# A change to a kernel

A Trainium2 kernel in raw Bass. Each change is traced through the code before it is run; then its result is given, and at the end why.

## The inputs

From the reference program:

~~~python
kernel_name = 'mk_seq_preln_d1_jaxref_r8_ece8f1'
~~~

The reference program's inputs, by name, type and shape:

~~~text
L0_attn_x: float32 [8, 512, 128]
L0_attn_w_cq: float32 [128, 96]
L0_attn_g_qnorm: float32 [96]
L0_attn_w_dq_nope: float32 [96, 512]
L0_attn_w_dq_rope: float32 [96, 1024]
L0_attn_w_ckv: float32 [128, 32]
L0_attn_g_kvnorm: float32 [32]
L0_attn_w_dk_nope: float32 [32, 512]
L0_attn_w_dv: float32 [32, 512]
L0_attn_w_krope: float32 [128, 64]
L0_attn_w_imp: float32 [128, 1]
L0_attn_w_selk: float32 [128, 1536]
L0_attn_w_selv: float32 [128, 512]
L0_attn_w_wink: float32 [128, 1536]
L0_attn_w_winv: float32 [128, 512]
L0_attn_w_gate: float32 [128, 3]
L0_attn_w_proj: float32 [512, 128]
L0_ffn_Wr: float32 [128, 64]
L0_ffn_br: float32 [64]
L0_ffn_Wup: float32 [64, 128, 32]
L0_ffn_bup: float32 [64, 32]
L0_ffn_Wgate: float32 [64, 128, 32]
L0_ffn_bgate: float32 [64, 32]
L0_ffn_Wdown: float32 [64, 32, 128]
L0_ffn_bdown: float32 [64, 128]
~~~

## The kernel

This version passes the check below. Parts that the changes do not touch are left out, as marked.

~~~python
from contextlib import ExitStack
import numpy as np
import concourse.bass as bass
from concourse import mybir
F32 = mybir.dt.float32
BF16 = mybir.dt.bfloat16
I32 = mybir.dt.int32
ALU = mybir.AluOpType
ACT = mybir.ActivationFunctionType
AX = mybir.AxisListType
P = 128
B, T, C = 8, 512, 128
NH, NOPE, ROPE, VD = 16, 32, 64, 32
QL, KVL, KEEP = 96, 32, 32
CAT = QL + KVL + ROPE
HD = KVL + ROPE + NOPE
KD = ROPE + NOPE
HPG = 4
NG = NH // HPG
TT = T // P
NU = HPG * TT
EXPERTS, HID, GROUP, TOPK = 64, 32, 64, 16
NTOK = B * T
HALF = NTOK // 2
# ... lines 25 to 41 left out
RSQRT_MAGIC = float(0x5F3759DF)
SCORE_ROUNDS = [27, 23, 19, 15, 11, 7, 3, 0]
INDEX_ROUNDS = [9, 5, 1, 0]
CAND = 15
CONST = {}
_at = 0
for _name, _n in (("ident", P), ("mask", P), ("ropeC", TT * ROPE), ("ropeS", TT * ROPE), ("diag", HPG * VD),
# ... lines 49 to 52 left out
NCONST = _at
class Flag:
    def __init__(self, sem, per, base=0):
        self.sem, self.per, self.base = sem, per, base
    def at(self, it, n):
        return it * self.per + n + self.base
class Chain:
    def __init__(self, eng, flag, it):
        self.eng, self.flag, self.it, self.n = eng, flag, it, 0
# ... lines 62 to 67 left out
def build(nc, x, w_cat, w_imp, w_gate, g_q, g_kv, w_q, dqn_t, dkn_t, w_dv, w_wink, w_winv, w_selk, w_selv, w_proj,
          w_r, b_r, w_up, b_up, w_gt, b_gt, w_dn, b_dn, consts, bits, select, out):
    with ExitStack() as ctx:
        def sb(name, shape, dt=F32):
            return ctx.enter_context(nc.sbuf_tensor(name, shape, dt))
        def flag(name, per=1, base=0):
            return Flag(ctx.enter_context(nc.semaphore(name)), per, base)
        banks = ctx.enter_context(nc.psum_tensor("banks", [P, 8, 512], F32))
        def bank(i):
            return banks[:, i, :]
        xres = sb("xres", [P, B * TT, C])
        cst = sb("cst", [P, NCONST])
        cbits = sb("cbits", [P, len(SCORE_ROUNDS) * CAND], I32)
        identb = sb("identb", [P, P], BF16)
        maskb = sb("maskb", [P, P], BF16)
        wcat = sb("wcat", [P, CAT])
        wimp = sb("wimp", [P, 1])
        wgate = sb("wgate", [P, 3])
        gq = sb("gq", [QL, 2])
        k1s = sb("k1s", [P, 1])
        wr = sb("wr", [P, EXPERTS])
        brb = sb("brb", [P, EXPERTS])
        bup = sb("bup", [P, HT])
        bgt = sb("bgt", [P, HT])
        bdn = sb("bdn", [P, 2, C])
# ... lines 93 to 97 left out
        wq = part(QL, NH * HD)
        wink = part(P, NH * KD)
        winv = part(P, NH * VD)
        wselk = part(P, NH * KD)
        wselv = part(P, NH * VD)
        wdv = part(KVL, NH * VD)
# ... lines 104 to 114 left out
        k1 = sb("k1", [P, TT, HD])
# ... lines 116 to 128 left out
        qk = sb("qk", [P, 2, 2 * HPG, HD])
# ... lines 130 to 134 left out
        kstok = sb("kstok", [P, HPG, HD])
        ksraw = sb("ksraw", [KEEP, HPG, KD])
        ksT = sb("ksT", [P, HPG, KEEP])
        vsd = sb("vsd", [P, HPG * VD])
        p2 = sb("p2", [P, TT * HPG, KEEP])
        p2T = sb("p2T", [P, T])
# ... lines 141 to 173 left out
        dqn = pTo[:].rearrange("p a b c -> p (a b c)")[0:NOPE, 0:NH * QL]
        dkn = pTo[:].rearrange("p a b c -> p (a b c)")[0:NOPE, NH * QL:NH * (QL + KVL)]
# ... lines 176 to 194 left out
        siluT, gateT, hT = hid[:, 0:2], hid[:, 2:4], hid[:, 4:6]
        fblk = [p2T, xnT]
        frest = [p2[:].rearrange("p a b -> p (a b)"), attT[:]]
        fpart = prob[:, 0].rearrange("p a b -> p (a b)").bitcast(BF16)[:, 0:3 * T].rearrange("p (i c) -> p i c", i=3)
        fsel = prob[0:3 * SORT, 1].rearrange("p a b -> p (a b)").bitcast(BF16)\
            .rearrange("p (s g c) -> p s g c", s=2, g=EXPERTS // SORT)
        yout = [xn, sq]
        yrec = sb("yrec", [P, 2, TT])
        def K(name, rows=slice(0, P)):
# ... lines 204 to 210 stand in the diff
        xn_ready, pe_xnT, act_xnT = flag("xn_ready"), flag("pe_xnT"), flag("act_xnT")
        pe_cat, act_cat = flag("pe_cat", 2), flag("act_cat", 2)
        k1_ab, k1_ready = flag("k1_ab"), flag("k1_ready")
        roots_ready, nq_ready, k1_summed = flag("roots_ready"), flag("nq_ready"), flag("k1_summed")
        pe_nq, act_nq, pe_k1, act_k1, k1T_ready = (flag("pe_nq"), flag("act_nq"), flag("pe_k1"), flag("act_k1"),
                                                   flag("k1T_ready"))
        pe_imp, imp_read, key_row, pe_key, sel_ready = (flag("pe_imp"), flag("imp_read"), flag("key_row"),
                                                        flag("pe_key"), flag("sel_ready"))
# ... lines 219 to 224 left out
        pe_tq, act_tq, pe_tk, act_tk = flag("pe_tq", TT), flag("act_tq", TT), flag("pe_tk", TT), flag("act_tk", TT)
        pe_v3, act_v3, pe_v1, act_v1 = flag("pe_v3"), flag("act_v3"), flag("pe_v1"), flag("act_v1")
        pe_sel, act_sel, vsd_ready, ks_ab, ks_sum, pe_ksT, act_ksT = (
            flag("pe_sel"), flag("act_sel"), flag("vsd_ready"), flag("ks_ab"), flag("ks_sum"), flag("pe_ksT"),
            flag("act_ksT"))
        pe_s2T, act_s2T, pe_s2, s2_shift, act_e2, n2_ready, p2_ready, pe_t2, act_t2 = (
            flag("pe_s2T"), flag("act_s2T"), flag("pe_s2"), flag("s2_shift"), flag("act_e2"), flag("n2_ready"),
            flag("p2_ready"), flag("pe_t2"), flag("act_t2"))
        scored, maxed, weighed, rec_ready, normed, turned, pT_ready = (
            flag("scored", NU), flag("maxed", NU), flag("weighed", NU), flag("rec_ready", NU), flag("normed", NU),
            flag("turned", NU), flag("pT_ready", NU))
        summed, pe_osel, att_ready, pe_y, x_done = (flag("summed", TT), flag("pe_osel"), flag("att_ready"),
                                                    flag("pe_y"), flag("x_done"))
        dve_t = flag("dve_t", N_T)
        x2_ready, pe_x2T, act_x2T, spilled = flag("x2_ready"), flag("pe_x2T"), flag("act_x2T"), flag("spilled", 16)
        lg_read = flag("lg_read")
        pe_lg, lg_ready, act_lg, probs_ready = flag("pe_lg"), flag("lg_ready"), flag("act_lg"), flag("probs_ready")
        pe_runs, act_runs, presorted = flag("pe_runs"), flag("act_runs"), flag("presorted", len(PASSES), base=1)
        joined = flag("joined")
        score_kept, runs_kept, ld_runs = flag("score_kept", 16, base=16), flag("runs_kept", 16, base=16), flag("ld_runs")
        dve_r = flag("dve_r")
        cnt_ready, pe_cnt = flag("cnt_ready"), flag("pe_cnt")
        above_ready, above_counted, routed_ready = flag("above_ready"), flag("above_counted"), flag("routed_ready")
        fblk_ready, fpart_ready, fsplit, placed = (flag("fblk_ready", 2), flag("fpart_ready", 2), flag("fsplit", 8),
                                                   flag("placed", 2 * 6 * 16))
        pe_up, act_up, pe_gt, pe_f, gate_mul, h_ready, pe_dn = (
            flag("pe_up", 2 * HT), flag("act_up", 2 * HT), flag("pe_gt", 2 * HT), flag("pe_f", 2 * HT),
            flag("gate_mul", 2 * HT, base=1), flag("h_ready", 2 * HT), flag("pe_dn", 2 * HT, base=1))
        dve_e = flag("dve_e", 4)
# ... lines 254 to 265 stand in the diff
                         (wdn.rearrange("p (m c) -> p m c", m=HT), w_dn.rearrange("(m p) c -> p m c", p=P))]
        @block.sync
        def _(sp):
# ... lines 269 to 277 stand in the diff
                sp.dma_start(x2dram[tb], attT[:]).then_inc(spilled.sem, 16)
            sp.sem_inc(runs_kept.sem, runs_kept.base)
            sp.sem_inc(score_kept.sem, score_kept.base)
            with sp.Fori(1, B) as b:
                tb = b - 1
                spill(tb)
                sp.wait_ge(act_runs.sem, act_runs.at(tb, 1))
                sp.dma_start(score_dram[tb], probT[:]).then_inc(score_kept.sem, 16)
                sp.wait_ge(presorted.sem, presorted.at(tb, len(PASSES)))
                sp.dma_start(sorted_dram[tb], runs[1][:]).then_inc(runs_kept.sem, 16)
            sp.wait_ge(score_kept.sem, 16 * (B - 1) + score_kept.base)
            sp.wait_ge(runs_kept.sem, 16 * (B - 1) + runs_kept.base)
            sp.wait_ge(x_done.sem, B * NG)
            for kept, dst in ((score_dram, score), (sorted_dram, sortA)):
                for half, n in ((0, NBLK), (1, NBLK - 1)):
                    sp.dma_start(dst[half * EXPERTS:(half + 1) * EXPERTS, 0:n * T].rearrange("e (b c) -> e b c", c=T),
                                 kept[half * NBLK:half * NBLK + n].rearrange("b e c -> e b c"))\
                        .then_inc(ld_runs.sem, 16)
            spill(B - 1)
            sp.wait_ge(spilled.sem, 16 * B)
            sp.dma_start(x2nT.rearrange("p (b c) -> p b c", b=B), x2dram.rearrange("b p c -> p b c"))\
                .then_inc(ld_e.sem, 16)
            for dst, src in loads_experts:
                sp.dma_start(dst, src).then_inc(ld_e.sem, 16)
            def place(jj, half):
                for i in range(3):
                    if i < 2:
                        sp.wait_ge(fsplit.sem, fsplit.at(jj, half * 4 + 2 * i + 1))
                    else:
                        sp.wait_ge(fpart_ready.sem, fpart_ready.at(jj, half + 1))
                    for e in range(EXPERTS // SORT):
                        a = half * EXPERTS + e * SORT
                        sp.dma_start(fsel[i * SORT:(i + 1) * SORT, half, e], fpart[a:a + SORT, i])\
                            .then_inc(placed.sem, 16)
            def block_of(jj, last):
                for half in range(2):
                    if half == 0:
                        place(jj, 1)
                    elif not last:
                        place(jj + 1, 0)
                    sp.wait_ge(y_ready.sem, y_ready.at(jj, half + 1))
                    sp.dma_start(out.rearrange("(b t p) c -> b p t c", t=TT, p=P)[half * NBLK + jj],
                                 yout[half][:]).then_inc(stored.sem, 16)
            place(0, 0)
            with sp.Fori(0, NBLK - 1) as jj:
                block_of(jj, False)
            block_of(NBLK - 1, True)
# ... lines 325 to 335 stand in the diff
                pool.tensor_tensor(p, p, rec[:, u % 2].unsqueeze(2).to_broadcast([P, 2, span(u)]), ALU.mult)\
                    .then_inc(normed.sem, 1)
            def sum_heads(S, t):
                pool.wait_ge(rope_ab.sem, rope_ab.at(S, t + 1))
                pool.tensor_tensor(qk[:, t % 2, :, KVL:KVL + ROPE], ra[:], rb[:], ALU.add).then_inc(rope_sum.sem, 1)
            def sum_selected(S):
                pool.wait_ge(ks_ab.sem, ks_ab.at(S, 1))
                pool.tensor_tensor(kstok[0:KEEP, :, KVL:KVL + ROPE], ra[0:KEEP, 0:HPG], rb[0:KEEP, 0:HPG], ALU.add)\
                    .then_inc(ks_sum.sem, 1)
            def latents(pb):
                pool.wait_ge(roots_ready.sem, roots_ready.at(pb, 1))
                pool.tensor_tensor(pc[:, :, 0:QL], pc[:, :, 0:QL], st[:, 28:32].unsqueeze(2).to_broadcast([P, TT, QL]),
                                   ALU.mult).then_inc(nq_ready.sem, 1)
                pool.tensor_tensor(k1[:, :, 0:KVL], pc[:, :, QL:QL + KVL],
                                   st[:, 32:36].unsqueeze(2).to_broadcast([P, TT, KVL]), ALU.mult)\
                    .then_inc(k1_ready.sem, 1)
            def sum_shared(pb):
                pool.wait_ge(k1_ab.sem, k1_ab.at(pb, 1))
                pool.tensor_tensor(k1[:, :, KVL:KVL + ROPE], ra[:, 0:TT], rb[:, 0:TT], ALU.add)\
                    .then_inc(k1_summed.sem, 1)
            def normalise_selected(S):
                pool.wait_ge(n2_ready.sem, n2_ready.at(S, 1))
                pool.tensor_tensor(p2[:], p2[:], n2[:, 2].unsqueeze(2).to_broadcast([P, TT * HPG, KEEP]), ALU.mult)\
# ... lines 359 to 398 left out
            def block_of(jj, last):
                for half in range(2):
# ... lines 401 to 405 left out
                    pool.tensor_tensor(yout[half][:].rearrange("p t c -> p (t c)"),
                                       yout[half][:].rearrange("p t c -> p (t c)"),
                                       xres[:, bass.ds((half * NBLK + jj) * TT, TT), :].rearrange("p t c -> p (t c)"),
                                       ALU.add).then_inc(y_ready.sem, 1)
            pool.wait_ge(routed_ready.sem, 1)
            pool.tensor_copy(fblk[0][:], routed[:, 0:T]).then_inc(fblk_ready.sem, 1)
            pool.wait_ge(routed_ready.sem, 2)
            with pool.Fori(0, NBLK - 1) as jj:
                block_of(jj, False)
            block_of(NBLK - 1, True)
# ... lines 416 to 421 stand in the diff
            side = bank(7)
            def xnT_out(pb):
                act.wait_ge(pe_xnT.sem, pe_xnT.at(pb, 1))
                act.activation(xnT[:], bank(3), ACT.Copy).then_inc(act_xnT.sem, 1)
            def cat_out(pb, i):
                act.wait_ge(pe_cat.sem, pe_cat.at(pb, i + 1))
                src = side if i else bank(3)
                if i:
                    act.activation(gl[:, 0:3], src[:, 2 * CAT:2 * CAT + 3], ACT.Copy)
                act.activation(pc[:, 2 * i:2 * i + 2].rearrange("p t c -> p (t c)"), src[:, 0:2 * CAT], ACT.Copy)\
                    .then_inc(act_cat.sem, 1)
            def nq_out(pb):
                if isinstance(pb, int) and pb == 0:
                    act.wait_ge(gq_ready.sem, 1)
                act.wait_ge(pe_nq.sem, pe_nq.at(pb, 1))
                act.activation(nqT[:], side[0:QL, :], ACT.Copy, scale=gq[:, 1:2]).then_inc(act_nq.sem, 1)
            def k1_out(pb):
                act.wait_ge(pe_k1.sem, pe_k1.at(pb, 1))
                act.activation(k1n[:], side, ACT.Copy, scale=k1s[:]).then_inc(act_k1.sem, 1)
# ... lines 441 to 451 left out
            def q_out(S, t):
                act.wait_ge(pe_q.sem, pe_q.at(S, t + 1))
                act.activation(qk[:, t % 2, 0:HPG].rearrange("p h d -> p (h d)"), bank(1), ACT.Copy)\
                    .then_inc(act_q.sem, 1)
            def k_out(S, t):
                act.wait_ge(pe_k.sem, pe_k.at(S, t + 1))
                act.activation(qk[:, t % 2, HPG:, KVL:HD],
                               side[:, 0:HPG * KD].rearrange("p (h d) -> p h d", h=HPG), ACT.Copy)\
                    .then_inc(act_k.sem, 1)
            def tq_out(S, t, par):
                act.wait_ge(pe_tq.sem, pe_tq.at(S, t + 1))
                src = side if t == 3 else bank(1)
                act.activation(qT[:, par, :, t * P:(t + 1) * P], src.rearrange("p (h c) -> p h c", h=HPG), ACT.Copy)\
# ... lines 465 to 478 left out
            def sel_out(S):
                act.wait_ge(pe_sel.sem, pe_sel.at(S, 1))
                act.activation(ksraw[:].rearrange("p h d -> p (h d)"), side[0:KEEP, 0:HPG * KD], ACT.Copy)
                act.activation(kstok[0:KEEP, :, KVL + ROPE:HD],
                               side[0:KEEP, 0:HPG * KD].rearrange("p (h d) -> p h d", h=HPG)[:, :, ROPE:KD],
# ... lines 484 to 494 left out
            def t2_out(S):
                act.wait_ge(pe_t2.sem, pe_t2.at(S, 1))
                act.activation(p2T[:], side, ACT.Copy).then_inc(act_t2.sem, 1)
# ... lines 498 to 507 left out
            def att_out(it, tb=None):
                act.wait_ge(summed.sem, summed.at(it, TT))
                if tb is not None:
                    act.wait_ge(spilled.sem, spilled.at(tb, 16))
                act.activation(attT[:], bank(6), ACT.Copy).then_inc(att_ready.sem, 1)
# ... lines 513 to 515 left out
            def runs_out(tb, final=False):
                act.wait_ge(pe_runs.sem, pe_runs.at(tb, 1))
                act.wait_ge(presorted.sem, presorted.at(tb, 0))
                act.wait_ge(score_kept.sem, score_kept.at(tb, 0))
                for dst in [probT[:]] + [score[EXPERTS:P, (NBLK - 1) * T:]] * final:
                    dst = dst.rearrange("e (i s c) -> e i s c", s=2, c=P)
                    for s in range(2):
                        src = bank(3)[s * EXPERTS:(s + 1) * EXPERTS, 0:2 * P]
                        act.activation(dst[:, :, s], src.rearrange("e (i c) -> e i c", c=P), ACT.Copy)
# ... lines 525 to 584 left out
                        if g == 1 and not first and u == 1:
                            runs_out(b - 1)
                    if u == 3 and not (first and g == 0):
                        att_out(it - 1, b - 1 if g == 1 and not first else None)
            xnT_out(0)
            cat_out(0, 0)
            cat_out(0, 1)
            gate_exp(0)
            imp_out(0)
# ... lines 594 to 599 stand in the diff
                if t < TT - 1:
                    q_out(0, t + 1)
                    k_out(0, t + 1)
                tq_out(0, t, 0)
                tk_out(0, t, 0)
            v3_out(0, 0, 0)
            v1_out(0, 0)
            sel_out(0)
            ksT_out(0)
# ... lines 609 to 635 left out
        def _(pe):
            pe.sem_inc(pe_dn.sem, pe_dn.base)
            pe.wait_ge(ld_w.sem, 16 * len(loads))
            pe.wait_ge(cast_done.sem, 2)
            for h in range(NH):
                mm = pe.matmul(bank(0)[0:QL, h * KVL:(h + 1) * KVL], dqn[:, h * QL:(h + 1) * QL],
                               dkn[:, h * KVL:(h + 1) * KVL], start=True, stop=True)
# ... lines 643 to 647 left out
            def xnT_in(pb):
                pe.wait_ge(xn_ready.sem, xn_ready.at(pb, 1))
                for t in range(TT):
                    mm = pe.transpose(side_c[:, tile(t)], xn[:, t], ident)
                mm.then_inc(pe_xnT.sem, 1)
            def cat_in(pb, i):
                dst = side if i else side_c
                for t in range(2):
                    mm = pe.matmul(dst[:, t * CAT:(t + 1) * CAT], xnT[:, tile(2 * i + t)], wcat[:],
                                   start=True, stop=True)
                if i:
                    pe.wait_ge(xsb_ready.sem, xsb_ready.at(pb, 1))
                    mm = pe.matmul(dst[:, 2 * CAT:2 * CAT + 3], xsb[:], wgate[:], start=True, stop=True)
                mm.then_inc(pe_cat.sem, 1)
            def imp_in(pb):
                pe.matmul(side[0:1, :], wimp[:], xnT[:], start=True, stop=True).then_inc(pe_imp.sem, 1)
            def nq_in(pb):
                pe.wait_ge(nq_ready.sem, nq_ready.at(pb, 1))
                for t in range(TT):
                    mm = pe.transpose(side[0:QL, tile(t)], pc[:, t, 0:QL], ident)
                mm.then_inc(pe_nq.sem, 1)
            def k1_in(pb):
                pe.wait_ge(k1_ready.sem, k1_ready.at(pb, 1))
                for t in range(TT):
                    mm = pe.transpose(side[:, tile(t)], k1[:, t], ident)
                mm.then_inc(pe_k1.sem, 1)
            def key_in(pb):
                pe.wait_ge(key_row.sem, key_row.at(pb, 1))
                for t in range(TT):
                    mm = pe.matmul(side_c[:, t:t + 1], row_a[:, tile(t)], K("ones", slice(0, 1))[:, 0:1],
# ... lines 678 to 684 left out
            def q_in(S, t, gn, batch):
                if gn == 0 and t == 0:
                    pe.wait_ge(act_nq.sem, act_nq.at(batch, 1))
                pe.matmul(side_b, nqT[:, tile(t)], wq[:, gn * HPG * HD:(gn + 1) * HPG * HD], start=True, stop=True)\
                    .then_inc(pe_q.sem, 1)
            def k_in(S, t, gn):
                pe.matmul(side[:, 0:HPG * KD], xnT[:, tile(t)], wink[:, gn * HPG * KD:(gn + 1) * HPG * KD],
                          start=True, stop=True).then_inc(pe_k.sem, 1)
            def tq_in(S, t):
                pe.wait_ge(rope_sum.sem, rope_sum.at(S, t + 1))
                dst = side if t == 3 else side_b
                for h in range(HPG):
                    mm = pe.transpose(dst[:, tile(h)], qk[:, t % 2, h], ident)
                mm.then_inc(pe_tq.sem, 1)
            def tk_in(S, t):
                for h in range(HPG):
                    mm = pe.transpose(side[:, tile(h)], qk[:, t % 2, HPG + h], ident)
                mm.then_inc(pe_tk.sem, 1)
            def v3_in(S, gn):
                for t in range(TT):
                    mm = pe.matmul(side_b[:, tile(t)], xnT[:, tile(t)], winv[:, gn * HPG * VD:(gn + 1) * HPG * VD],
                                   start=True, stop=True)
                mm.then_inc(pe_v3.sem, 1)
            def v1_in(S, gn, batch):
                pe.wait_ge(act_k1.sem, act_k1.at(batch, 1))
                for t in range(TT):
                    mm = pe.matmul(side[:, tile(t)], k1n[0:KVL, tile(t)], wdv[:, gn * HPG * VD:(gn + 1) * HPG * VD],
                                   start=True, stop=True)
                mm.then_inc(pe_v1.sem, 1)
            def sel_in(S, gn, batch):
                pe.wait_ge(selT_ready.sem, selT_ready.at(batch, 1))
                pe.matmul(side[0:KEEP, 0:HPG * KD], selT[:, 0], wselk[:, gn * HPG * KD:(gn + 1) * HPG * KD],
                          start=True, stop=True)
                pe.matmul(side[:, HPG * KD:], selT[:].rearrange("p h k -> p (h k)"),
                          wselv[:, gn * HPG * VD:(gn + 1) * HPG * VD], start=True, stop=True).then_inc(pe_sel.sem, 1)
            def ksT_in(S):
                pe.wait_ge(ks_sum.sem, ks_sum.at(S, 1))
                for h in range(HPG):
                    mm = pe.transpose(side[:, tile(h)], kstok[:, h], ident)
# ... lines 724 to 731 left out
            def s2_in(S):
                pe.wait_ge(act_s2T.sem, act_s2T.at(S, 1))
                for t in range(TT):
                    mm = pe.transpose(side[:, tile(t)], p2[:, t * HPG:(t + 1) * HPG].rearrange("p h k -> p (h k)"),
                                      ident)
                mm.then_inc(pe_s2.sem, 1)
            def t2_in(S):
                pe.wait_ge(p2_ready.sem, p2_ready.at(S, 1))
                for t in range(TT):
                    mm = pe.transpose(side[:, tile(t)], p2[:, t * HPG:(t + 1) * HPG].rearrange("p h k -> p (h k)"),
                                      ident)
                mm.then_inc(pe_t2.sem, 1)
            def scores(it, b, g, u, first):
# ... lines 745 to 755 left out
                for a, keys in ((0, k1T), (1, k3T[:, par, h])):
                    pe.matmul(out_[:, a], qT[:, par, h, tile(qt)], keys[:, 0:W],
                              start=True, stop=False, skip_group_check=True)
                    mm = pe.matmul(out_[:, a, tile(qt)], identb[:], maskb[:], start=False, stop=True,
                                   skip_group_check=True)
                mm.then_inc(scored.sem, 1)
            def turn(it, u, very_first=False):
# ... lines 763 to 766 left out
                    pe.wait_ge(pT_ready.sem, pT_ready.at(it, u if u == NARROW else u - 1))
                elif not very_first:
                    pe.wait_ge(pT_ready.sem, pT_ready.at(it - 1, NU))
                for a in range(2):
                    for kb in range(u // HPG + 1):
                        mm = pe.transpose(turn_tiles(u)[:, a, tile(kb)], probs(u)[:, a, tile(kb)], ident)
                mm.then_inc(turned.sem, 1)
            def weigh_selected(it, first):
                pe.wait_ge(vsd_ready.sem, vsd_ready.at(it, 1))
                pe.wait_ge(act_t2.sem, act_t2.at(it, 1))
                if not first:
                    pe.wait_ge(att_ready.sem, att_ready.at(it - 1, 1))
                pe.matmul(bank(6), vsd[:], p2T[:], start=True, stop=False, skip_group_check=True)\
                    .then_inc(pe_osel.sem, 1)
            def weigh_values(it, g, qt):
                pe.wait_ge(pT_ready.sem, pT_ready.at(it, (qt + 1) * HPG))
                pe.wait_ge(act_v1.sem, act_v1.at(it, 1))
                for a in range(2):
                    for kb in range(qt + 1):
                        for h in range(HPG):
                            mm = pe.matmul(bank(6)[h * VD:(h + 1) * VD, tile(qt)], v13[:, g % 2, a, kb, h],
                                           turned_tile(qt)[:, h, a, tile(kb)], start=False,
                                           stop=(a == 1 and kb == qt), skip_group_check=True,
                                           tile_position=(0, h * VD))
                mm.then_inc(summed.sem, 1)
            def project(it, g):
                pe.wait_ge(att_ready.sem, att_ready.at(it, 1))
# ... lines 794 to 796 left out
                mm.then_inc(pe_y.sem, 1)
            def x2T_in(tb):
                pe.wait_ge(x2_ready.sem, x2_ready.at(tb, 1))
                for t in range(TT):
                    mm = pe.transpose(side[:, tile(t)], xn[:, t], ident)
                mm.then_inc(pe_x2T.sem, 1)
            def router_in(tb):
                pe.wait_ge(act_x2T.sem, act_x2T.at(tb, 1))
                for t in range(TT):
                    mm = pe.matmul(side[:, t * EXPERTS:(t + 1) * EXPERTS], attT[:, tile(t)], wr[:],
                                   start=True, stop=True)
                mm.then_inc(pe_lg.sem, 1)
            def runs_in(tb):
                pe.wait_ge(probs_ready.sem, probs_ready.at(tb, 1))
                for i in range(TT // 2):
                    mm = pe.transpose(side_c[:, tile(i)], ptok[:, 2 * i:2 * i + 2].rearrange("p t e -> p (t e)"),
                                      ident)
                mm.then_inc(pe_runs.sem, 1)
            def group(b, g, first, last):
# ... lines 816 to 822 left out
                for u in range(NU):
# ... lines 824 to 829 left out
                    elif u == 9 and not start:
                        pe.wait_ge(x_done.sem, x_done.at(it - 1, 1))
# ... lines 832 to 945 left out
                    if opening:
                        if u == 6:
                            pe.wait_ge(x_done.sem, x_done.at(it - 1, 1))
# ... lines 949 to 952 left out
                    if sides and g == 3:
                        if u == 5:
                            pe.wait_ge(x_done.sem, x_done.at(it - 1, 1))
# ... lines 956 to 959 left out
            pe.wait_ge(act_xnT.sem, act_xnT.at(0, 1))
            cat_in(0, 0)
            pe.wait_ge(act_cat.sem, act_cat.at(0, 1))
            cat_in(0, 1)
            pe.wait_ge(act_cat.sem, act_cat.at(0, 2))
            imp_in(0)
            pe.wait_ge(imp_read.sem, imp_read.at(0, 1))
            nq_in(0)
            pe.wait_ge(act_nq.sem, act_nq.at(0, 1))
# ... lines 969 to 974 stand in the diff
            pe.wait_ge(act_k.sem, act_k.at(0, 1))
            k_in(0, 1, 0)
            pe.wait_ge(act_q.sem, act_q.at(0, 2))
            tq_in(0, 0)
            pe.wait_ge(act_k.sem, act_k.at(0, 2))
            tk_in(0, 0)
            for t in range(1, TT):
                if t < TT - 1:
                    pe.wait_ge(act_tq.sem, act_tq.at(0, t))
# ... lines 984 to 1024 left out
            for n in range(len(SCORE_ROUNDS) + 1 + len(INDEX_ROUNDS)):
                width = 1 if n == len(SCORE_ROUNDS) else CAND
                pe.wait_ge(cnt_ready.sem, n + 1)
                pe.matmul(bank(4)[:, 0:width], K("ones"), cnt[:, 0:width], start=True, stop=True).then_inc(pe_cnt.sem, 1)
            n += 1
            for m, c in (("pair", 0), ("lower", 1)):
                n += 1
                pe.wait_ge(cnt_ready.sem, n)
                pe.matmul(bank(4)[:, c:c + 1], K(m), cnt[:, c:c + 1], start=True, stop=True).then_inc(pe_cnt.sem, 1)
            pe.wait_ge(above_counted.sem, 1)
            pe.matmul(bank(5)[:, 0:1], K("pair"), cabove[:], start=True, stop=True).then_inc(pe_cnt.sem, 1)
            pe.wait_ge(ld_e.sem, 16 * (len(loads_experts) + 1))
# ... lines 1037 to 1053 left out
            def down(jj, n):
                half, m = divmod(n, HT)
                if m == 0:
                    pe.wait_ge(y_scaled.sem, y_scaled.at(jj, half))
                    pe.wait_ge(fblk_ready.sem, fblk_ready.at(jj, half + 1))
                    for t in range(TT):
                        pe.matmul(bank(7)[:, t:t + 1], fblk[half][:, t * P:(t + 1) * P], K("half")[:, half:half + 1],
                                  start=True, stop=True)
                    for t in range(TT):
                        pe.matmul(bank(6)[:, t * C:(t + 1) * C], fblk[half][:, t * P:(t + 1) * P], bdn[:, half],
                                  start=(t == 0), stop=False, skip_group_check=True)
                pe.wait_ge(h_ready.sem, h_ready.at(jj, n + 1))
                for t in range(TT):
                    mm = pe.matmul(bank(6)[:, t * C:(t + 1) * C], hT[:, n % 2, t * P:(t + 1) * P],
                                   wdn[:, m * C:(m + 1) * C], start=False, stop=(m == HT - 1),
                                   skip_group_check=True)
                mm.then_inc(pe_dn.sem, 1)
            def block_of(jj, last):
                for n in range(2 * HT):
                    if n + 1 < 2 * HT:
                        up(jj, n + 1)
                    elif not last:
                        up(jj + 1, 0)
                    down(jj, n)
            up(0, 0)
            with pe.Fori(0, NBLK - 1) as jj:
                block_of(jj, False)
# ... lines 1081 to 1091 stand in the diff
            side = bank(7)
            def rsqrt(step, v, y, t, parts=(0, 1)):
                if 0 in parts:
                    step(dve.tensor_scalar(t.bitcast(I32), v.bitcast(I32), 1, None, ALU.logical_shift_right))
                    step(dve.tensor_scalar(y.bitcast(I32), t.bitcast(I32), -1.0, RSQRT_MAGIC, ALU.mult, ALU.add))
                for _ in range((0 in parts) + 2 * (1 in parts)):
                    step(dve.scalar_tensor_tensor(t, y, -0.5, y, ALU.mult, ALU.mult))
                    step(dve.tensor_tensor(t, t, v, ALU.mult))
                    step(dve.scalar_tensor_tensor(y, t, 1.5, y, ALU.add, ALU.mult))
            def norm(step, rows, k, ready):
                mean, var, y, tmp = st[:, 0:4], st[:, 4:8], st[:, 8:12], st[:, 12:16]
                if k == 0:
                    step(dve.tensor_scalar(xn[:], rows, 1.0, None, ALU.mult))
                    step(dve.tensor_reduce(mean, xn[:], AX.X, ALU.add))
                if k == 1:
                    step(dve.tensor_scalar(mean, mean, 1.0 / C, None, ALU.mult))
                    step(dve.tensor_tensor(xn[:], xn[:], mean.unsqueeze(2).to_broadcast([P, TT, C]), ALU.subtract))
                if k == 2:
                    step(dve.tensor_tensor(sq[:], xn[:], xn[:], ALU.mult))
                    step(dve.tensor_reduce(var, sq[:], AX.X, ALU.add))
                if k == 3:
                    step(dve.tensor_scalar(var, var, 1.0 / C, EPS_LN, ALU.mult, ALU.add))
# ... lines 1114 to 1116 left out
                if k == 5:
                    dve.tensor_tensor(xn[:], xn[:], y.unsqueeze(2).to_broadcast([P, TT, C]), ALU.mult)\
                        .then_inc(ready.sem, 1)
            def rope(src, cosine, sine, a, b_):
                H = ROPE // 2
                dve.tensor_tensor(a, src, cosine, ALU.mult)
                dve.tensor_tensor(b_[..., 0:H], src[..., H:ROPE], sine[..., 0:H], ALU.mult)
                return dve.tensor_tensor(b_[..., H:ROPE], src[..., 0:H], sine[..., H:ROPE], ALU.mult)
            def table(name):
                return K(name).rearrange("p (t c) -> p t c", t=TT)
            def rows_of(batch):
                return xres[:, bass.ds(batch * TT, TT), :]
            def mean_of_batch(step, pb):
                dve.wait_ge(act_xnT.sem, act_xnT.at(pb, 1))
                step(dve.tensor_reduce(st[:, 16:17], xnT[:], AX.X, ALU.add))
                dve.tensor_scalar(xsb[:], K("ones"), st[:, 16:17], 1.0 / T, ALU.mult, ALU.mult)\
                    .then_inc(xsb_ready.sem, 1)
            ms = st[:, 20:28]
            def squares(step, pb):
                dve.wait_ge(act_cat.sem, act_cat.at(pb, 2))
                step(dve.tensor_tensor(sq[:], pc[:, :, 0:QL + KVL], pc[:, :, 0:QL + KVL], ALU.mult))
                step(dve.tensor_reduce(ms[:, 0:4], sq[:, :, 0:QL], AX.X, ALU.add))
                step(dve.tensor_reduce(ms[:, 4:8], sq[:, :, QL:QL + KVL], AX.X, ALU.add))
            def roots(step, parts=(0, 1)):
                if 0 in parts:
                    step(dve.tensor_scalar(ms[:, 0:4], ms[:, 0:4], 1.0 / QL, EPS_RMS, ALU.mult, ALU.add))
                    step(dve.tensor_scalar(ms[:, 4:8], ms[:, 4:8], 1.0 / KVL, EPS_RMS, ALU.mult, ALU.add))
# ... lines 1144 to 1146 left out
            def rope_shared(pb):
                if not (isinstance(pb, int) and pb == 0):
                    dve.wait_ge(ks_sum.sem, ks_sum.at(pb * NG - 1, 1))
                rope(pc[:, :, QL + KVL:], table("ropeC"), table("ropeS"), ra[:, 0:TT], rb[:, 0:TT])\
# ... lines 1151 to 1154 left out
            def gates(step, pb):
# ... lines 1156 to 1159 left out
                dve.tensor_scalar(gate[:], gl[:, 4:7], gl[:, 8:9], None, ALU.mult).then_inc(gates_ready.sem, 1)
# ... lines 1161 to 1165 left out
            def ranks(step, pb):
# ... lines 1167 to 1169 left out
                dve.tensor_tensor(row_a, row_a, row_b, ALU.mult).then_inc(key_row.sem, 1)
            def one_hot(step, pb):
                dve.wait_ge(pe_key.sem, pe_key.at(pb, 1))
                step(dve.tensor_copy(key[:], bank(3)[:, 0:TT]))
                dve.tensor_tensor(selm[:], K("count").unsqueeze(1).to_broadcast([P, TT, KEEP]),
# ... lines 1175 to 1180 left out
            def rope_heads(S, t):
# ... lines 1182 to 1186 left out
                rope(qk[:, t % 2, :, KVL:KVL + ROPE], cs, sn, ra[:], rb[:]).then_inc(rope_ab.sem, 1)
            def vsd_out(S):
                dve.wait_ge(act_sel.sem, act_sel.at(S, 1))
                dve.scalar_tensor_tensor(vsd[:], side[:, HPG * KD:], gate[:, 1:2], K("diag"), ALU.mult, ALU.mult)\
# ... lines 1191 to 1222 left out
            def turned_out(it, u, first=False):
                qt, h = divmod(u, HPG)
                dve.wait_ge(turned.sem, turned.at(it, u + 1))
                if h == 0:
                    if qt >= 2:
                        dve.wait_ge(summed.sem, summed.at(it, qt - 1))
                    elif not first:
                        dve.wait_ge(summed.sem, summed.at(it - 1, qt + 3))
                dve.tensor_copy(turned_tile(qt)[:, h, :, 0:span(u)], turn_tiles(u))\
                    .then_inc(pT_ready.sem, 1)
            def add_share(it, batch):
                rows = rows_of(batch).rearrange("p t c -> p (t c)")
                dve.wait_ge(pe_y.sem, pe_y.at(it, 1))
                if not (isinstance(it, int) and it == 0):
                    dve.wait_ge(x_done.sem, x_done.at(it, 0))
                dve.tensor_tensor(rows, rows, bank(3), ALU.add).then_inc(x_done.sem, 1)
            lg, le = (sq[:, 2 * i:2 * i + 2].rearrange("p a (b e) -> p (a b) e", e=EXPERTS) for i in range(2))
            def router_logits(step, tb):
                dve.wait_ge(pe_lg.sem, pe_lg.at(tb, 1))
                dve.tensor_tensor(lg, side[:, 0:TT * EXPERTS].rearrange("p (t e) -> p t e", t=TT),
                                  brb[:].unsqueeze(1).to_broadcast([P, TT, EXPERTS]), ALU.add).then_inc(lg_read.sem, 1)
# ... lines 1244 to 1247 left out
            def router_probs(step, tb):
# ... lines 1249 to 1251 left out
                dve.tensor_tensor(ptok[:], le,
                                  st[:, 52:56].unsqueeze(2).to_broadcast([P, TT, EXPERTS]), ALU.mult)\
                    .then_inc(probs_ready.sem, 1)
            def presort(tb, k):
# ... lines 1256 to 1260 left out
                if k == MERGE:
                    dve.wait_ge(runs_kept.sem, runs_kept.at(tb, 0))
# ... lines 1263 to 1268 left out
            def group(b, g, first, last, chains):
# ... lines 1270 to 1279 left out
                for u in range(NU):
# ... lines 1281 to 1314 left out
                    if g == 0 and not first:
                        step = chains["t"]
                        if u == 5:
                            dve.wait_ge(x_done.sem, x_done.at(it - 1, 1))
# ... lines 1319 to 1339 left out
                            roots(step, (1,))
                            gate_logits(step, b + 1)
                        if u == 13:
                            gates(step, b + 1)
                    if not first and presorts(g, u):
                        for k in range(presorts(g, u)):
                            presort(b - 1, sum(presorts(i // NU, i % NU) for i in range(g * NU + u)) + k)
                if sides:
                    step_s.close()
# ... lines 1349 to 1354 stand in the diff
            rope_shared(0)
            roots(step)
            gates(step, 0)
            for t in range(TT):
                if t == 0:
                    dve.wait_ge(k1_ready.sem, k1_ready.at(0, 1))
                rope_heads(0, t)
            dve.wait_ge(imp_read.sem, imp_read.at(0, 1))
            for _ in range(KEEP // 8):
                top_round(step)
            ranks(step, 0)
            one_hot(step, 0)
            selT_out(0)
            step.close()
            vsd_out(0)
            rope_selected(0)
            step = Chain(dve, dve_s, 0)
            selected_shift(step, 0)
# ... lines 1373 to 1378 stand in the diff
            with dve.Fori(1, B - 1) as b:
                for g in range(NG):
                    group(b, g, False, False, chains)
            for g in range(NG):
                group(B - 1, g, False, True, chains)
            it = B * NG - 1
            one_over(it, NU - 1)
            turned_out(it, NU - 2)
            turned_out(it, NU - 1)
            add_share(it, B - 1)
            step = Chain(dve, dve_t, B - 1)
            dve.wait_ge(x_done.sem, x_done.at(it, 1))
# ... lines 1391 to 1399 left out
            dve.wait_ge(ld_runs.sem, 4 * 16)
# ... lines 1401 to 1403 left out
            src, dst = sortA, 1
            size = 2 * T
            while size <= HALF:
                step(compare(dve, src, bufs[dst], size, size // 2))
                src, dst = bufs[dst], 1 - dst
                src, dst = halvings(dve, step, src, dst, bufs, size // 2)
                size *= 2
            other = routed
            step(dve.tensor_copy(other[0:EXPERTS, :], src[EXPERTS:P, :]))
            step(dve.tensor_copy(other[EXPERTS:P, :], src[0:EXPERTS, :]))
            dve.tensor_tensor(bufs[dst][0:EXPERTS, :], src[0:EXPERTS, :], other[0:EXPERTS, ::-1], ALU.max)
            step(dve.tensor_tensor(bufs[dst][EXPERTS:P, :], src[EXPERTS:P, :], other[EXPERTS:P, ::-1], ALU.min))
            src, dst = bufs[dst], 1 - dst
            src, dst = halvings(dve, step, src, dst, bufs, HALF)
            srt = src.rearrange("p (g k) -> p g k", k=GROUP)
# ... lines 1419 to 1422 left out
            for r in range(len(SCORE_ROUNDS)):
                step(dve.tensor_tensor(cand[:].bitcast(I32), cbits[:, r * CAND:(r + 1) * CAND],
# ... lines 1425 to 1430 left out
                step(dve.scalar_tensor_tensor(found[:, 0:CAND], bank(4)[:, 0:CAND], float(BUDGET), cand[:],
                                              ALU.is_ge, ALU.mult))
# ... lines 1433 to 1441 left out
            step(dve.tensor_scalar(room, bank(4)[:, 0:1], -1.0, float(BUDGET), ALU.mult, ALU.add))
            step(dve.tensor_scalar(gkey[:], gm[:, 1], -1e6, 1e6, ALU.mult, ALU.add))
            step(dve.tensor_tensor(gkey[:], gkey[:], K("gidx"), ALU.add))
            step(dve.memset(found[:], 0.0))
            for r in range(len(INDEX_ROUNDS)):
                a = CONST["irnd"][0] + r * CAND
                step(dve.tensor_scalar(cand[:], cst[:, a:a + CAND], found[:, CAND:CAND + 1], None, ALU.add))
# ... lines 1449 to 1453 left out
                step(dve.scalar_tensor_tensor(found[:, 0:CAND], bank(4)[:, 0:CAND], room, cand[:],
                                              ALU.is_le, ALU.mult))
# ... lines 1456 to 1459 left out
            step(dve.tensor_tensor(gm[:, 0], gm[:, 3], glast[:], ALU.mult))
            step(dve.tensor_scalar(gm[:, 1], gm[:, 3], -BIG, BIG, ALU.mult, ALU.add))
# ... lines 1462 to 1470 left out
            step(dve.tensor_scalar(rs[:, 5:6], bank(4)[:, 0:1], float(GROUP), None, ALU.mult))
# ... lines 1472 to 1476 left out
            step(dve.scalar_tensor_tensor(higher, score, low, score, ALU.is_gt, ALU.mult))
# ... lines 1478 to 1482 left out
            for c in (slice(0, T), slice(T, HALF)):
                step(dve.scalar_tensor_tensor(sortB[:, c], sortA[:, c], rs[:, 6:7], equal[:, c], ALU.is_le, ALU.mult))
                dve.scalar_tensor_tensor(routed[:, c], sortB[:, c], low, higher[:, c], ALU.mult, ALU.add)\
# ... lines 1486 to 1507 left out
            def block_of(jj, last):
                step = Chain(dve, dve_e, jj)
                for n in range(2 * HT):
# ... lines 1511 to 1513 left out
                    dve.scalar_tensor_tensor(gateT[:, n % 2], bank(2 + n % 2), bgt[:, m:m + 1], siluT[:, n % 2],
                                             ALU.add, ALU.mult).then_inc(gate_mul.sem, 1)
# ... lines 1516 to 1521 left out
                    dve.tensor_tensor(hT[:, n % 2], gateT[:, n % 2], bank(4 + n % 2), ALU.mult)\
# ... lines 1523 to 1527 left out
                    if m == HT - 1:
# ... lines 1529 to 1532 left out
                        dve.tensor_tensor(yout[half][:], bank(6).rearrange("p (t c) -> p t c", t=TT),
                                          yrec[:, 1].unsqueeze(2).to_broadcast([P, TT, C]), ALU.mult)\
# ... lines 1535 to 1547 left out
def compare(dve, src, dst, size, d):
    k = size if 2 * d == size else 2 * d
    a = src.rearrange("p (n k) -> p n k", k=k)
    o = dst.rearrange("p (n k) -> p n k", k=k)
# ... lines 1552 to 1556 left out
def halvings(dve, step, src, dst, bufs, size):
    d = size // 2
    while d >= 1:
        step(compare(dve, src, bufs[dst], 0, d))
        src, dst = bufs[dst], 1 - dst
        d //= 2
    return src, dst
def constants():
# ... lines 1565 to 1569 left out
    parts = {
        "ident": np.eye(P),
        "mask": np.where(lane[None, :] > lane[:, None], MASKED, 0.0),
# ... lines 1573 to 1583 left out
    cst = np.zeros((P, NCONST), np.float32)
    for name, (i, j) in CONST.items():
        cst[:, i:j] = parts[name]
    bits = np.tile(np.concatenate([np.arange(1, CAND + 1) << s for s in SCORE_ROUNDS]), (P, 1)).astype(np.int32)
    expert = np.arange(HT)[:, None] * EPT + lane[None, :] // HID
    sel = (np.arange(3 * SORT)[:, None, None] % SORT == expert[None] % SORT) * 1.0
    return cst, bits, sel
def kernel(**inputs):
# ... lines 1592 to 1597 left out
    cst, bits, sel = constants()
    def rope_first(m):
        m = m.reshape(C, NH, KD)
        return np.concatenate([m[:, :, NOPE:], m[:, :, :NOPE]], 2).reshape(C, NH * KD)
    arrays = {
        "x": A("x").reshape(NTOK, C),
        "w_cat": np.concatenate([A("w_cq"), A("w_ckv"), A("w_krope")], 1),
        "w_imp": A("w_imp"), "w_gate": A("w_gate"),
        "g_q": A("g_qnorm").reshape(QL, 1), "g_kv": A("g_kvnorm").reshape(KVL, 1),
        "w_q": np.concatenate([A("w_dq_rope").reshape(QL, NH, ROPE), A("w_dq_nope").reshape(QL, NH, NOPE)], 2),
        "dqn_t": A("w_dq_nope").reshape(QL, NH, NOPE).transpose(2, 1, 0).reshape(NOPE, NH * QL),
        "dkn_t": A("w_dk_nope").reshape(KVL, NH, NOPE).transpose(2, 1, 0).reshape(NOPE, NH * KVL),
        "w_dv": A("w_dv"), "w_wink": rope_first(A("w_wink")), "w_winv": A("w_winv"),
        "w_selk": rope_first(A("w_selk")), "w_selv": A("w_selv"), "w_proj": A("w_proj"),
        "w_r": F("Wr"), "b_r": F("br").reshape(EXPERTS),
# ... lines 1613 to 1615 left out
        "consts": cst, "bits": bits, "select": sel.astype(ml_dtypes.bfloat16),
# ... lines 1617 to 1627 left out
~~~

## The check

Each version is built for the chip and then run in the instruction-level simulator with its race detector on. The run must end, and the outputs must be finite and agree with the reference within bounds. A version can fail by a data race, a semaphore race, a deadlock, NaN or inf, wrong values, a read of memory that it has not written, or a refusal by the build. The simulator fills memory that was never written with NaN and refuses most reads of bytes that still belong to an earlier tile.

## Change 1, to the kernel above

~~~diff
--- before.py
+++ after.py
@@ -204,7 +204,7 @@
             a, b = CONST[name]
             return cst[rows, a:b]
         ident = K("ident")
-        ld_x, ld_w, ld_e = flag("ld_x"), flag("ld_w"), flag("ld_e")
+        ld_x, ld_w, ld_later, ld_e = flag("ld_x"), flag("ld_w"), flag("ld_later"), flag("ld_e")
         cast_done, zero_done = flag("cast_done"), flag("zero_done")
         pe_abs, act_abs, gq_ready = flag("pe_abs"), flag("act_abs"), flag("gq_ready")
         dve_p = flag("dve_p", N_P)
@@ -254,12 +254,13 @@
         y_scaled, y_ready, stored = flag("y_scaled", 2, base=1), flag("y_ready", 2), flag("stored", 32, base=16)
         block = ctx.enter_context(nc.Block())
         loads = [
-            (cst[:], consts), (cbits[:], bits), (wcat[:], w_cat), (wimp[:], w_imp), (wgate[:], w_gate),
-            (gq[:, 0:1], g_q), (k1s[0:KVL, :], g_kv), (dqn, dqn_t), (dkn, dkn_t),
-            (wq.rearrange("p (h d) -> p h d", h=NH)[:, :, KVL:HD], w_q),
-            (wdv, w_dv), (wink, w_wink), (winv, w_winv), (wselk, w_selk), (wselv, w_selv),
+            (cst[:], consts), (wcat[:], w_cat), (wgate[:], w_gate), (dqn, dqn_t), (dkn, dkn_t), (wimp[:], w_imp),
+            (wq.rearrange("p (h d) -> p h d", h=NH)[:, :, KVL:HD], w_q), (gq[:, 0:1], g_q), (k1s[0:KVL, :], g_kv),
+        ]
+        loads_later = [
+            (wink, w_wink), (winv, w_winv), (wdv, w_dv), (wselk, w_selk), (wselv, w_selv),
             (wproj.rearrange("p (g c) -> p g c", g=NG), w_proj.rearrange("(g p) c -> p g c", p=P)),
-            (wr[:], w_r), (brb[:], b_r.partition_broadcast(P)),
+            (wr[:], w_r), (brb[:], b_r.partition_broadcast(P)), (cbits[:], bits),
             (bup[:], b_up), (bgt[:], b_gt), (bdn[0:EXPERTS, 0, :], b_dn), (bdn[EXPERTS:P, 1, :], b_dn),
         ]
         loads_experts = [(wup, w_up), (wgt, w_gt), (selw[0:3 * SORT], select),
@@ -269,9 +270,11 @@
             sp.sem_inc(stored.sem, stored.base)
             tokens = x.rearrange("(n p) c -> p n c", p=P)
             sp.dma_start(xres[:, 0:TT], tokens[:, 0:TT]).then_inc(ld_x.sem, 16)
-            sp.wait_ge(zero_done.sem, 5)
+            sp.wait_ge(zero_done.sem, 2)
             for dst, src in loads:
                 sp.dma_start(dst, src).then_inc(ld_w.sem, 16)
+            for dst, src in loads_later:
+                sp.dma_start(dst, src).then_inc(ld_later.sem, 16)
             sp.dma_start(xres[:, TT:], tokens[:, TT:]).then_inc(ld_x.sem, 16)
             def spill(tb):
                 sp.wait_ge(act_x2T.sem, act_x2T.at(tb, 1))
@@ -325,11 +328,8 @@
             sp.wait_ge(stored.sem, 16 * B + stored.base)
         @block.gpsimd
         def _(pool):
-            pool.memset(k1[:], 0.0).then_inc(zero_done.sem, 1)
-            pool.memset(qk[:], 0.0).then_inc(zero_done.sem, 1)
-            pool.memset(kstok[:], 0.0).then_inc(zero_done.sem, 1)
-            pool.memset(k1s[:], 1.0 / NH).then_inc(zero_done.sem, 1)
-            pool.memset(bdn[:], 0.0).then_inc(zero_done.sem, 1)
+            for tile, value in ((k1s, 1.0 / NH), (bdn, 0.0), (k1, 0.0), (qk, 0.0), (kstok, 0.0)):
+                pool.memset(tile[:], value).then_inc(zero_done.sem, 1)
             def normalise(it, u):
                 pool.wait_ge(rec_ready.sem, rec_ready.at(it, u + 1))
                 p = probs(u)
@@ -416,6 +416,7 @@
         @block.scalar
         def _(act):
             act.wait_ge(ld_w.sem, 16 * len(loads))
+            act.wait_ge(zero_done.sem, 5)
             act.wait_ge(pe_abs.sem, 1)
             act.activation(wq.rearrange("p (h d) -> p h d", h=NH)[:, :, 0:KVL],
                            bank(0)[0:QL, :].rearrange("p (h d) -> p h d", h=NH), ACT.Copy).then_inc(act_abs.sem, 1)
@@ -594,6 +595,7 @@
             nq_out(0)
             k1_out(0)
             shared_keys(0)
+            act.wait_ge(ld_later.sem, 16 * len(loads_later))
             q_out(0, 0)
             k_out(0, 0)
             for t in range(TT):
@@ -969,6 +971,7 @@
             k1_in(0)
             pe.wait_ge(act_k1.sem, act_k1.at(0, 1))
             q_in(0, 0, 0, 0)
+            pe.wait_ge(ld_later.sem, 16 * len(loads_later))
             k_in(0, 0, 0)
             pe.wait_ge(act_q.sem, act_q.at(0, 1))
             q_in(0, 1, 0, 0)
@@ -1081,11 +1084,7 @@
             block_of(NBLK - 1, True)
         @block.vector
         def _(dve):
-            dve.wait_ge(ld_w.sem, 16 * len(loads))
-            dve.tensor_copy(identb[:], ident).then_inc(cast_done.sem, 1)
-            dve.tensor_copy(maskb[:], K("mask")).then_inc(cast_done.sem, 1)
             dve.memset(carrier[:], 0.0)
-            dve.tensor_scalar(gq[:, 1:2], gq[:, 0:1], float(KD) ** -0.5, None, ALU.mult).then_inc(gq_ready.sem, 1)
             for f in (gate_mul, y_scaled, presorted):
                 dve.sem_inc(f.sem, f.base)
             dve.wait_ge(ld_x.sem, 16)
@@ -1349,6 +1348,10 @@
             step = Chain(dve, dve_p, 0)
             for k in range(6):
                 norm(step, rows_of(0), k, xn_ready)
+            dve.wait_ge(ld_w.sem, 16 * len(loads))
+            dve.tensor_copy(identb[:], ident).then_inc(cast_done.sem, 1)
+            dve.tensor_copy(maskb[:], K("mask")).then_inc(cast_done.sem, 1)
+            dve.tensor_scalar(gq[:, 1:2], gq[:, 0:1], float(KD) ** -0.5, None, ALU.mult).then_inc(gq_ready.sem, 1)
             mean_of_batch(step, 0)
             squares(step, 0)
             gate_logits(step, 0)
@@ -1373,6 +1376,7 @@
             selected_sum(step, 0)
             step.close()
             dve.wait_ge(ld_x.sem, 32)
+            dve.wait_ge(ld_later.sem, 16 * len(loads_later))
             chains = {}
             for g in range(NG):
                 group(0, g, True, False, chains)
~~~

### Trace

1. The hunks, in order.
   - Flags: a new semaphore `ld_later`.
   - Load lists: `loads` shrinks, the rest becomes `loads_later`.
   - SP: waits `zero_done` 2 instead of 5, then issues both lists, on `ld_w` and `ld_later`.
   - GpSimd: memset order becomes `k1s`, `bdn`, `k1`, `qk`, `kstok`, written as a loop whose variable is `tile`.
   - ACT: adds `zero_done` 5 at its start, and `ld_later` before `q_out(0, 0)`.
   - PE: adds `ld_later` before `k_in(0, 0, 0)`.
   - DVE: the `ld_w` wait, two casts and the `gq` scale move behind the first `norm`; `ld_later` is added before `group(0, ...)`.

2. Load counts. The old list holds 22 transfers. The new `loads` holds `cst`, `wcat`, `wgate`, `dqn`, `dkn`, `wimp`, `wq`, `gq`, `k1s`: 9, so the wait is 144. `loads_later` holds five weights, `wproj`, `wr`, `brb`, `cbits`, `bup`, `bgt` and two `bdn` halves: 13, so 208. 9 + 13 = 22, with no destination lost. Each wait asks for the full total of its own semaphore, so no partial completion can meet it. The Trainium skill's DMA page says that only the full count means the data landed, and both waits respect that.

3. `zero_done` at 2. Which buffers do memset and DMA share? `k1s[0:KVL, :]` and the two `bdn` halves. The loop puts exactly `k1s` and `bdn` first, so values 1 and 2 belong to them. All increments come from one engine. The skill's PSUM page calls the GpSimd queue strict FIFO, and its GPSIMD page says that an instruction completes when all eight cores are done; it warns that cores drift between consecutive instructions, but a core takes its shares in order, so the third memset cannot finish on all cores before the first two have. Value 2 therefore covers both buffers. The other three are no DMA destination in either list.

4. Who lost the ordering on `k1`, `qk` and `kstok`? Formerly `ld_w` implied all five memsets for PE, ACT and DVE.
   - ACT now waits `zero_done` 5 before any activation, so `q_out`, `k_out` and `sel_out` write `qk` and `kstok` afterwards.
   - PE waits `act_xnT.at(0, 1)` before `cat_in(0, 0)`, an increment ACT makes after its zero wait. Its transposes of `k1`, `qk` and `kstok` come later.
   - DVE waits `act_xnT` in `mean_of_batch`, before `rope_heads`.
   - GpSimd's own write of `k1` in `latents` waits `roots_ready`. The DVE work behind that passes `squares`, which waits `act_cat.at(pb, 2)`, again after ACT's wait. So even cross-core drift on GpSimd is covered.

5. Does anything before those points touch the three buffers? PE's opening matmuls read `dqn` and `dkn` and write bank 0; DVE's `norm` touches `xn`, `sq`, `st` and `xres`. Neither does.

6. `norm` now runs before DVE's `ld_w` wait. Its inputs are `rows_of(0)`, i.e. `xres[:, 0:4]`, guarded by `dve.wait_ge(ld_x.sem, 16)`, which stays ahead. Printed steps k=0 to 3 and 5 use immediates and `st` only; `rsqrt` uses `RSQRT_MAGIC` as an immediate. Lines 1114 to 1116 are left out, so k=4 is not fully seen. The first reader of `cst` on DVE is then the `identb` cast, directly behind the `ld_w` wait.

7. Can `ld_x` 16 be met by the second token load? That load posts 16 on the same semaphore, and the DMA page warns about two DMAs sharing one. SP issues it behind 22 other transfers, as in the passing order; neither version made DVE's wait precede the issue of that load. The hunk changes when DVE reaches the wait, not which increments can reach it. A residual risk remains, with nothing new in the set of increments.

8. Deadlock through the moved casts? PE stops on `cast_done` 2 before its first matmul. DVE reaches the casts after `ld_x` 16, `norm` and `ld_w` 144. `norm` waits only on its own chain in the printed lines. PE then does the absorbed matmuls and raises `pe_abs`; ACT proceeds; PE's `xnT_in` finds `xn_ready` at 1 already. DVE next waits `act_xnT` in `mean_of_batch`, with the casts already behind it. `gq_ready` is raised before that too, ahead of ACT's `nq_out`. No cycle.

9. Does the `dve_p` chain lose its count? The moved copies are plain instructions with their own increments, outside `step`, so `n` is unchanged. `gq[:, 1:2]` is [96, 1], written from `gq[:, 0:1]` loaded under `ld_w`. The opcodes and operands are the old ones.

10. Readers of `loads_later`. PE: `wink` first at `k_in(0, 0, 0)`, directly behind the new wait; `winv`, `wdv`, `wselk`, `wselv`, `wproj`, `wr` and `bdn` all come later on PE. Before the wait PE uses `wcat`, `wgate`, `wimp` and `wq`, all in `loads`. ACT: its uses before `q_out` are `gq` and `k1s` in the printed lines, under `ld_w`. DVE: `brb`, `cbits` and `bgt` come in or after `group`, behind its own wait. The DVE prologue's tables (`ropeC`, `ones`, `count`, `diag`) are in `cst`.

11. Can late weights be written over while in flight? Expert loads and `score`/`sortA` fills follow `x_done` at B * NG, which needs PE projections after its `ld_later` wait. `part` and its backing buffer are left out; whether a late destination overlaps a prologue buffer is not shown.

12. SP issues `loads_later` with no wait between, so PE's and ACT's new waits depend on nothing they themselves produce.

13. The name `tile`. In PE code `tile(t)` is a callable; the GpSimd loop makes `tile` local to that block function and leaves it bound to `kstok`. A `tile(...)` call there would break the build. No printed GpSimd line calls it: they use `span`, `probs`, `bass.ds`. Helpers defined outside the block keep their own binding. Lines 359 to 398 are left out.

14. Weighing. No printed line leads to a failure. The riskiest new access is DMA into `k1s` and `bdn` with three memsets outstanding, closed by the tuple order beginning `(k1s, 1.0 / NH), (bdn, 0.0)`. Next is the loss of the implied zero order, closed by `act.wait_ge(zero_done.sem, 5)`. What remains is unseen aliasing and the shadowed name. The version is expected to pass.

Verdict before the run: it passes the check (chance of passing: 87 in 100).

### Result

The version failed with a semaphore race.

~~~text
SemaphoreRace: SP (I-77) increments semaphore 100:ld_x from 16 to 32 and is not ordered after DVE (I-8872)'s wait for it >= 16, which can be met by SP (I-53) (incremented it to 16) and also by this update: on hardware the wait may pass after either.
~~~

## Trying a fix

The message pairs SP's second token load (I-77, `ld_x` from 16 to 32) with DVE's `dve.wait_ge(ld_x.sem, 16)` (I-8872), meant for the first load (I-53). SP issues I-77 behind 9 + 13 = 22 loads, but waits on neither load nor DVE: issue order does not order completion increments. Step 7 saw the shared semaphore and dismissed it. Formerly DVE first waited for `ld_w` at 352, over loads issued behind I-53; that wait likely settled the 16 beforehand. The change moved it behind `norm`. It is enough that I-77's increment comes after DVE's wait or after I-53's full 16. An SP wait for 16 just before I-77 supplies the second, keeps `norm` early and leaves the later wait for 32 right. `ld_w` and `ld_later` are waited on only at their totals.

~~~diff
--- before.py
+++ after.py
@@ -276,4 +276,5 @@
             for dst, src in loads_later:
                 sp.dma_start(dst, src).then_inc(ld_later.sem, 16)
+            sp.wait_ge(ld_x.sem, 16)
             sp.dma_start(xres[:, TT:], tokens[:, TT:]).then_inc(ld_x.sem, 16)
             def spill(tb):
~~~

Before the second token load is issued, only the first can raise `ld_x` to 16, so SP's new wait is unambiguous and orders the second increment after all that DVE's wait counts. The first load depends on nothing, so no deadlock arises, and no total changes. The remaining risk is a second fault hidden by this early stop, such as the wait for `zero_done` 2 or aliasing of late weights in left-out lines; neither looks likely. Chance of passing: 86 in 100.

The patched version passed the check.

The pass confirms that the order from the first load to the second closes the race, and no second fault showed; the patched version was not run on a chip. The patch cures the fault and leaves the early `norm` in place. It gives up SP's freedom to issue the second token load, and all that follows it, before the first has landed. A DVE wait for `ld_w` ahead of `dve.wait_ge(ld_x.sem, 16)` would also mend it, but would undo part of the change. That the old `ld_w` wait settled the count remains an inference.

## Why change 1 failed

A wait for at least a count is safe from an increment that it did not count if that increment is ordered after the wait, or after the increments that the wait counted. The Trainium skill's DMA page gives the hardware side: two DMAs in flight on one semaphore can fill a count together, so 16 does not prove that the first landed.

Before the change, DVE's full `ld_w` wait stood first. By that page's strongly ordered increments, a full count that includes the 128-partition `cst` load shows that each engine's earlier writes of the first token load landed, so the old order was sound. That the checker counts it so is inferred from the pass.

A chip could be harmed: `norm` could read rows of `xres` that have not landed. Twenty-two transfers lie between the two token loads, so it may be rare (not run).

The trace in hindsight. Step 7 raised the right question and closed it wrongly: "The hunk changes when DVE reaches the wait, not which increments can reach it." It checked whether SP's issue of the second load followed DVE's wait, which was false in both versions, and assumed that the moved `ld_w` wait had no bearing on `ld_x`. SP issues the first token load before all of `loads`, so the wait that the diff takes from ahead of `dve.wait_ge(ld_x.sem, 16)` had bearing. The step cited the warning about shared semaphores, then left it as "residual risk".

Step 6 relied on the same wait as a guard for `xres[:, 0:4]`, which it no longer was. Step 14 repeated the error with "No printed line leads to a failure", and its list of what remains, "unseen aliasing and the shadowed name", left out the shared `ld_x`. The recounts in step 2 hold. The patched version supplies on SP the order that step 7 took for unneeded.

To carry over. When a change moves or removes a wait, check each wait that used to follow it, on the same engine or on one that it ordered, for a partial count of a semaphore shared by several DMAs, since the removed wait may have been what proved the first DMA landed. Give each DMA that is awaited separately its own semaphore, or order the next DMA on that semaphore after the wait or after the first one's full count, for instance by a wait on the issuing engine. Another wait that already proves the first DMA landed, as a full `ld_w` wait ahead of the `ld_x` wait did here, also protects the data, but it is easily lost when code moves.
